# A change to a kernel

A Trainium2 kernel in raw Bass. Each change is traced through the code before it is run; then its result is given, and at the end why.

## The inputs

From the reference program:

~~~python
kernel_name = 'mk_prb_d2_jaxref_r8_0b889a'
~~~

The reference program's inputs, by name, type and shape:

~~~text
L0_attn_x: float32 [4, 512, 256]
L0_attn_Wz: float32 [256, 256]
L0_attn_bz: float32 [256]
L0_attn_Wn: float32 [256, 256]
L0_attn_bn: float32 [256]
L0_ffn_router_w: float32 [8, 256]
L0_ffn_gate_w: float32 [8, 256, 176]
L0_ffn_up_w: float32 [8, 256, 176]
L0_ffn_down_w: float32 [8, 176, 256]
L0_ffn_s_gate_w: float32 [256, 352]
L0_ffn_s_gate_b: float32 [352]
L0_ffn_s_up_w: float32 [256, 352]
L0_ffn_s_up_b: float32 [352]
L0_ffn_s_down_w: float32 [352, 256]
L0_ffn_s_down_b: float32 [256]
L1_attn_W_DKV_w: float32 [64, 256]
L1_attn_W_DKV_b: float32 [64]
L1_attn_W_UK_w: float32 [2048, 64]
L1_attn_W_UK_b: float32 [2048]
L1_attn_W_UV_w: float32 [2048, 64]
L1_attn_W_UV_b: float32 [2048]
L1_attn_W_KR_w: float32 [64, 128]
L1_attn_W_KR_b: float32 [64]
L1_attn_W_DQ_w: float32 [192, 256]
L1_attn_W_DQ_b: float32 [192]
L1_attn_W_UQ_w: float32 [2048, 192]
L1_attn_W_UQ_b: float32 [2048]
L1_attn_W_QR_w: float32 [64, 128]
L1_attn_W_QR_b: float32 [64]
L1_attn_W_O_w: float32 [256, 2048]
L1_attn_W_O_b: float32 [256]
L1_ffn_w_router: float32 [8, 256]
L1_ffn_wg: float32 [8, 640, 256]
L1_ffn_wu: float32 [8, 640, 256]
L1_ffn_wd: float32 [8, 256, 640]
L1_ffn_sg: float32 [2, 640, 256]
L1_ffn_su: float32 [2, 640, 256]
L1_ffn_sd: float32 [2, 256, 640]
~~~

## The kernel

This version passes the check below. Parts that the changes do not touch are left out, as marked.

~~~python
from contextlib import ExitStack
import concourse.bass as bass
from concourse import mybir
F32 = mybir.dt.float32
F32R = mybir.dt.float32r
I32 = mybir.dt.int32
U32 = mybir.dt.uint32
ALU = mybir.AluOpType
ACT = mybir.ActivationFunctionType
AX = mybir.AxisListType
P = 128
BATCH, SEQ, DIM = 4, 512, 256
TOKENS = BATCH * SEQ
NT = TOKENS // P
TPC = SEQ // P
KD = DIM // P
E = 8
TOPK = 2
MAX_TILES = (TOPK * TOKENS + E * (P - 1)) // P
# ... lines 20 to 25 stand in the diff
S0 = [128, 128, 96]
I1 = 640
C1 = 128
NSH = 2
def split_passes(a, b):
    return [(a[0], b[0]), (a[1], b[0]), (a[0], b[1])]
class Ctx:
    kept, phase = [], []
    def __init__(self, nc, stack):
        self.nc, self.stack = nc, stack
    def sb(self, name, shape, dt=F32):
        t = self.stack.enter_context(self.nc.sbuf_tensor(name, shape, dt))
        return t
    def sem(self, name):
        keep = name.startswith(("out_stored", "scattered", "gathered", "weights_in"))
        s = self.nc.alloc_semaphore(name=name)
        (self.kept if keep else self.phase).append(s)
        return s
def chain(engine, sem):
    count = [0]
    def link(ins):
        count[0] += 1
        ins.then_inc(sem, 1)
        engine.wait_ge(sem, count[0])
    return link
class NormRoute:
    def __init__(self, c, L):
        self.xn = c.sb(f"xn{L}", [P, NT, DIM])
        self.stats = c.sb(f"stats{L}", [P, NT, 6])
        self.mv = c.sb(f"mv{L}", [P, NT, 2])
        self.varp = c.sb(f"varp{L}", [P, NT])
        self.std = c.sb(f"std{L}", [P, NT])
        self.rstd = c.sb(f"rstd{L}", [P, NT])
        self.newton = c.sb(f"newton{L}", [P, NT])
        self.probs = c.sb(f"probs{L}", [P, NT, E])
        self.rexp = c.sb(f"rexp{L}", [P, NT, E])
        self.rmax = c.sb(f"rmax{L}", [P, NT])
        self.rden = c.sb(f"rden{L}", [P, NT])
        self.best = c.sb(f"best{L}", [P, TOPK, NT])
        self.besti = c.sb(f"besti{L}", [P, TOPK, NT])
        self.pick = c.sb(f"pick{L}", [P, TOPK, NT, E])
        self.cand = c.sb(f"cand{L}", [P, NT, E])
        self.mask = c.sb(f"mask{L}", [P, E, NT], F32R)
        self.tot = c.sb(f"tot{L}", [P, E, NT])
        self.rank = c.sb(f"rank{L}", [P, E, NT])
        self.cum = c.sb(f"cum{L}", [P, E, NT])
        self.slotf = c.sb(f"slotf{L}", [P, E, NT])
        self.over = c.sb(f"over{L}", [P, E, NT])
        self.ntile = c.sb(f"ntile{L}", [P, E])
        self.ctile = c.sb(f"ctile{L}", [P, E])
        self.base = c.sb(f"base{L}", [P, E])
        self.slotx = c.sb(f"slotx{L}", [P, TOPK, NT])
        self.tcmp = c.sb(f"tcmp{L}", [1, MAX_TILES, E - 1])
        self.teid = c.sb(f"teid{L}", [1, MAX_TILES])
# ... lines 80 to 103 left out
def norm_route_tensor(pe, G, n, ps):
    for g in range(PAIRS):
# ... lines 106 to 108 left out
        for k in range(KD):
            for j in range(2):
                last = pe.transpose(ps[:, g % 4, k * 256 + j * P:k * 256 + j * P + P],
                                    n.xn[:, 2 * g + j, k * P:(k + 1) * P], G.ident[:, :])
# ... lines 113 to 141 left out
def norm_route_vector(dve, G, n, ps, x, x_landed, softmax):
# ... lines 143 to 147 left out
    for t in range(NT):
        if x_landed is not None and t % TPC == 0:
            dve.wait_ge(x_landed[t // TPC], 16)
# ... lines 151 to 163 left out
    for t in range(NT):
        dve.tensor_scalar(n.xn[:, t, :], x[:, t, :], n.mv[:, t, 0:1], n.rstd[:, t:t + 1],
# ... lines 166 to 190 left out
    for r in range(TOPK):
# ... lines 192 to 205 left out
    for r in range(TOPK):
# ... lines 207 to 225 left out
    for r in range(TOPK):
# ... lines 227 to 230 left out
    link(dve.tensor_tensor(n.tcmp[:, :, :], G.tiota[:, :].unsqueeze(2).to_broadcast([1, MAX_TILES, E - 1]),
                           n.ctile[0:1, 0:E - 1].unsqueeze(1).to_broadcast([1, MAX_TILES, E - 1]), ALU.is_ge))
    link(dve.tensor_reduce(n.teid[:, :], n.tcmp[:, :, :], AX.X, ALU.add))
    dve.tensor_copy(G.eid[:, :], n.teid[:, :]).then_inc(n.eid_ready, 1)
def scatter_gpsimd(pool, G, n, sorted_x):
    for r in range(TOPK):
        pool.wait_ge(n.slots_ready, r + 1)
        for t in range(NT):
            pool.wait_ge(n.xn_ready, t + 1)
            pool.indirect_dma_start(sorted_x[:, :], bass.IndirectOffsetOnAxis(ap=G.slot[:, r, t:t + 1], axis=0),
                                    n.xn[:, t, :], None).then_inc(n.scattered, 16)
class Routed:
    def __init__(self, c, L, hidden, rows, banks):
        self.L, self.I, self.rows, self.n = L, hidden, rows, hidden // rows
# ... lines 245 to 263 left out
        self.y_up = c.sem(f"r{L}_y_up")
        self.y_stored = [c.sem(f"r{L}_y_stored{u}") for u in range(2)]
FIRST, LOOPS = 3, (MAX_TILES - 5) // 2
def tile_steps(engine, step):
    for k in range(FIRST):
        step(0, k)
    with engine.Fori(0, LOOPS) as i:
        step(i, FIRST)
        step(i, FIRST + 1)
    for t in range(FIRST + 2 * LOOPS, MAX_TILES):
        step(0, t)
def exists(i, k):
    return not isinstance(i, int) or 0 <= 2 * i + k < MAX_TILES
def rsync(sp, R, sorted_x, sorted_y, first):
# ... lines 278 to 283 left out
    def store(i, k):
        row = P * (2 * i + k)
        row = row if isinstance(i, int) else sp.snap(row)
        sp.wait_ge(R.y_up, 2 * i + (k + 1))
        sp.dma_start(sorted_y[bass.ds(row, P), :], R.y[:, k % 2, :]).then_inc(R.y_stored[k % 2], 16)
# ... lines 289 to 293 left out
    sp.wait_ge(first[0], first[1])
# ... lines 295 to 297 left out
    for t in range(MAX_TILES - 3, MAX_TILES):
        store(0, t)
    for u in range(2):
        sp.wait_ge(R.y_stored[u], 16 * ((MAX_TILES + 1 - u) // 2))
def rtensor(pe, G, R, W, ps, eid_ready, weights_landed):
# ... lines 303 to 313 left out
    def gate_up(i, k):
# ... lines 315 to 320 left out
        for b in range(R.banks):
            for d in range(KD):
                last = pe.matmul(ps[:, R.gates[k % 2] + b, 0:R.width], R.xT[:, k % 2, d * P:(d + 1) * P],
                                 W[:, bass.ds(at + (d * wide + b * R.width), R.width)],
# ... lines 325 to 334 left out
    def down(i, k):
# ... lines 336 to 338 left out
        if k >= 1:
            pe.wait_ge(R.y_up, 2 * i + k)
        for c in range(R.n):
            last = pe.matmul(ps[:, 7, 0:DIM], R.hT[:, k % 2, c * P:(c + 1) * P],
                             W[0:R.rows, bass.ds(at + (down0 + c * DIM), DIM)], start=(c == 0), stop=(c == R.n - 1))
# ... lines 344 to 361 left out
    down(0, MAX_TILES - 1)
def rscalar(act, R, ps):
# ... lines 364 to 368 left out
        act.wait_ge(R.gu_done, 2 * i + (k + 1))
        src = ps[:, R.gates[k % 2], 0:R.I] if R.banks == 1 else ps[:, 0:gw, 0:R.width]
        dst = R.silu[:, k % 2, :]
        dst = dst if R.banks == 1 else dst.rearrange("p (b w) -> p b w", b=gw)
        act.activation(dst, src, ACT.Silu).then_inc(R.silu_done, 1)
    def y_up(i, k):
        act.wait_ge(R.dn_done, 2 * i + (k + 1))
        if k >= 2:
            act.wait_ge(R.y_stored[k % 2], 16 * i + 16 * (k // 2))
        act.activation(R.y[:, k % 2, :], ps[:, 7, 0:DIM], ACT.Copy).then_inc(R.y_up, 1)
    def step(i, k):
        if exists(i, k + 2):
            x_up(i, k + 2)
        if R.banks > 1 and exists(i, k - 1):
            y_up(i, k - 1)
        if exists(i, k + 1):
            silu(i, k + 1)
        if R.banks == 1 and exists(i, k - 1):
            y_up(i, k - 1)
    x_up(0, 0)
    x_up(0, 1)
    silu(0, 0)
    tile_steps(act, step)
    y_up(0, MAX_TILES - 1)
def rvector(dve, R, ps):
    gw = R.banks // 2 if R.banks > 1 else 1
    def h(i, k):
        dve.wait_ge(R.silu_done, 2 * i + (k + 1))
        s = R.silu[:, k % 2, :]
        up = ps[:, R.gates[k % 2], R.I:2 * R.I] if R.banks == 1 else ps[:, gw:2 * gw, 0:R.width]
        dst, s = (R.h[:, :], s) if R.banks == 1 else (
            R.h[:, :].rearrange("p (b w) -> p b w", b=gw), s.rearrange("p (b w) -> p b w", b=gw))
        dve.tensor_tensor(dst, up, s, ALU.mult).then_inc(R.h_done, 1)
    def h_up(i, k):
        dve.wait_ge(R.h_tr, 2 * i + (k + 1))
        n = min(R.n, 4)
        if R.n > 4:
            dve.tensor_copy(R.hT[:, k % 2, 4 * P:R.n * P], ps[0:R.rows, 6, 0:(R.n - 4) * P])
        dve.tensor_copy(R.hT[:, k % 2, 0:n * P], ps[0:R.rows, 5, 0:n * P]).then_inc(R.h_up, 1)
    def step(i, k):
        h_up(i, k)
        if exists(i, k + 1):
            h(i, k + 1)
    h(0, 0)
    tile_steps(dve, step)
def gather_gpsimd(pool, G, R, sorted_y, first, second, gathered):
    for u in range(2):
        pool.wait_ge(R.y_stored[u], 16 * ((MAX_TILES + 1 - u) // 2))
    for t in range(NT):
        for r, dst in enumerate((first, second)):
# ... lines 419 to 427 stand in the diff
        dve.scalar_tensor_tensor(out=acc[:, t, :], in0=second[:, t, :], scalar=G.weight[:, 1, t:t + 1],
                                 in1=acc[:, t, :], op0=ALU.mult, op1=ALU.add).then_inc(summed, 1)
class LoopChain:
    def __init__(self, engine, sem, i, per):
        self.engine, self.sem, self.i, self.per, self.k = engine, sem, i, per, 0
    def __call__(self, ins):
        self.k += 1
        ins.then_inc(self.sem, 1)
        self.engine.wait_ge(self.sem, self.per * self.i + self.k)
    def close(self):
        assert self.k == self.per
def split_gpsimd(pool, raw, hi, lo, landed, steps, count):
    if landed is not None:
        pool.wait_ge(landed, 16)
    pool.tensor_copy(hi, raw).then_inc(steps, 1)
    pool.wait_ge(steps, count + 1)
    pool.tensor_tensor(lo, raw, hi, ALU.subtract).then_inc(steps, 1)
    return count + 2
def make_constants(nc, c, G):
    G.ident = c.sb("ident", [P, P])
    G.tri = c.sb("tri", [P, P])
    G.upper = c.sb("upper", [P, P], F32R)
    G.ones = c.sb("ones", [P, P], F32R)
    G.fones = c.sb("fones", [P, NT])
    G.zeros = c.sb("zeros", [P, DIM])
    G.eiota_i = c.sb("eiota_i", [P, NT, E], I32)
    G.eiota = c.sb("eiota", [P, NT, E])
    G.mult_i = c.sb("mult_i", [P, NT], I32)
    G.mult128 = c.sb("mult128", [P, NT])
    G.tiota_i = c.sb("tiota_i", [1, MAX_TILES], I32)
    G.tiota = c.sb("tiota", [1, MAX_TILES])
    G.weight = c.sb("weight", [P, TOPK, NT])
    G.slot = c.sb("slot", [P, TOPK, NT], U32)
    G.eid = c.sb("eid", [1, MAX_TILES], I32)
    filled, made = c.sem("filled"), c.sem("made")
    with nc.Block() as block:
        @block.gpsimd
        def _(pool):
            pool.memset(G.ident[:, :], 0.0).then_inc(filled, 1)
            pool.memset(G.tri[:, :], 1.0).then_inc(filled, 1)
            pool.memset(G.ones[:, :].bitcast(F32), 1.0).then_inc(filled, 1)
            pool.memset(G.fones[:, :], 1.0).then_inc(filled, 1)
            pool.memset(G.zeros[:, :], 0.0).then_inc(filled, 1)
            pool.iota(G.eiota_i[:, :, :], [[0, NT], [1, E]], base=0, channel_multiplier=0).then_inc(filled, 1)
            pool.iota(G.mult_i[:, :], [[P, NT]], base=0, channel_multiplier=0).then_inc(filled, 1)
            pool.iota(G.tiota_i[:, :], [[1, MAX_TILES]], base=0, channel_multiplier=0).then_inc(filled, 1)
            pool.wait_ge(filled, 8)
            pool.affine_select(out=G.ident[:, :], in_=G.ident[:, :], compare_op=ALU.not_equal, fill=1.0, base=0,
                               pattern=[[-1, P]], channel_multiplier=1).then_inc(made, 1)
            pool.affine_select(out=G.tri[:, :], in_=G.tri[:, :], compare_op=ALU.is_gt, fill=0.0, base=0,
                               pattern=[[1, P]], channel_multiplier=-1).then_inc(made, 1)
            pool.tensor_copy(G.eiota[:, :, :], G.eiota_i[:, :, :]).then_inc(made, 1)
            pool.tensor_copy(G.mult128[:, :], G.mult_i[:, :]).then_inc(made, 1)
            pool.tensor_copy(G.tiota[:, :], G.tiota_i[:, :]).then_inc(made, 1)
            pool.wait_ge(made, 5)
            pool.tensor_copy(G.upper[:, :], G.tri[:, :]).then_inc(made, 1)
            pool.wait_ge(made, 6)
def layer0(nc, G, ps, A, sorted_x, sorted_y, x_dram):
    with ExitStack() as stack:
        c = Ctx(nc, stack)
        n = NormRoute(c, 0)
# ... lines 489 to 494 stand in the diff
            (KD * (2 * DIM + 2 * SI0), KD * (2 * DIM + 2 * SI0) + len(S0) * DIM, len(S0))))
        z, keep, s = (raw[:, i * KD * SEQ:(i + 1) * KD * SEQ].rearrange("p (k c) -> p k c", k=KD) for i in range(3))
        gw_hi, gw_lo = (c.sb(f"gru_{s}", [P, KD, 2 * DIM], F32R) for s in ("hi", "lo"))
        gb, gbn, gb05 = c.sb("gru_b", [P, 4]), c.sb("gru_nb", [P, 2]), c.sb("gru_b05", [P, 2])
        su_hi, su_lo = (c.sb(f"sgu_{s}", [P, KD, 2 * SI0], F32R) for s in ("hi", "lo"))
        sd_hi, sd_lo = (c.sb(f"sd_{s}", [P, len(S0), DIM], F32R) for s in ("hi", "lo"))
        sb = c.sb("sgu_b", [P, 2 * len(S0)])
        db, db_hi, db_lo = (c.sb(f"db_{s}", [1, DIM], d) for s, d in (("w", F32), ("hi", F32R), ("lo", F32R)))
        h = c.sb("gru_h", [P, KD, SEQ])
        hf = c.sb("sh_h", [P, len(S0), SEQ])
        hs_hi, hs_lo = (c.sb(f"sh_{s}", [P, len(S0), SEQ], F32R) for s in ("hi", "lo"))
        x_landed = [c.sem(f"x_landed{i}") for i in range(BATCH)]
        (gw_in, gb_in, su_in, sd_in, sb_in, db_in, experts_in, zeroed, wsplit, gru_free, gru_mm, gates_done, gru_chain,
         gru_h, gate_done, up_done, silu_done, hf_done, hhi_done, hs_split, htr_done, down_done, bias_ready, summed) = (
            c.sem(f"{s}_0") for s in ("gw_in", "gb_in", "su_in", "sd_in", "sb_in", "db_in", "experts_in", "zeroed", "wsplit",
                              "gru_free", "gru_mm", "gates_done", "gru_chain", "gru_h", "gate_done", "up_done",
                              "silu_done", "hf_done", "hhi_done", "hs_split", "htr_done", "down_done", "bias_ready",
                              "summed"))
        gathered = [c.sem(f"gathered0_{g}") for g in range(BATCH)]
        GATE, UP = [6, 4, 6], [7, 5, 7]
        acc_flat = G.acc[:, :, :].rearrange("p t d -> p (t d)")
        x_flat = x[:, :, :].rearrange("p t d -> p (t d)")
        ps_flat = ps[:, :, :].rearrange("p b c -> p (b c)")
        CHUNK = TPC * DIM
        with nc.Block() as block:
            @block.sync
            def _(sp):
                for i in range(BATCH):
                    sp.dma_start(x[:, i * TPC:(i + 1) * TPC, :],
                                 x_dram[i * SEQ:(i + 1) * SEQ, :].rearrange("(t p) d -> p t d", p=P)
                                 ).then_inc(x_landed[i], 16)
                sp.dma_start(n.rw[:, :, :], A["L0_router"]).then_inc(n.rw_landed, 16)
                sp.dma_start(gw[:, :, :], A["gru_w"]).then_inc(gw_in, 16)
                sp.dma_start(gb[:, :], A["gru_b"]).then_inc(gb_in, 16)
                sp.dma_start(su[:, :, :], A["s0_gu"]).then_inc(su_in, 16)
                sp.dma_start(sd[:, :, :], A["s0_d"]).then_inc(sd_in, 16)
                sp.dma_start(sb[:, :], A["s0_b"]).then_inc(sb_in, 16)
                sp.dma_start(db[:, :], A["s0_db"]).then_inc(db_in, 16)
                sp.dma_start(sorted_x.rearrange("(p a) d -> p a d", p=P),
                             G.zeros[:, :].unsqueeze(1).to_broadcast([P, MAX_TILES, DIM])).then_inc(zeroed, 16)
                sp.dma_start(W[:, :], A["e0"]).then_inc(experts_in, 16)
                rsync(sp, R, sorted_x, sorted_y, (n.scattered, 16 * TOPK * NT))
            @block.gpsimd
            def _(pool):
                k = split_gpsimd(pool, gw[:, :, :], gw_hi[:, :, :], gw_lo[:, :, :], gw_in, wsplit, 0)
                k = split_gpsimd(pool, su[:, :, :], su_hi[:, :, :], su_lo[:, :, :], su_in, wsplit, k)
                k = split_gpsimd(pool, sd[:, :, :], sd_hi[:, :, :], sd_lo[:, :, :], sd_in, wsplit, k)
# ... lines 542 to 553 stand in the diff
                            w2 = [w[:, k, m * P:(m + 1) * P] for w in (gw_hi, gw_lo)]
                            x2 = [a[:, k, bass.ds(SEQ * i, SEQ)] for a in (G.xT_hi, G.xT_lo)]
                            for q, (a, b) in enumerate(split_passes(w2, x2)):
                                last = pe.matmul(ps[:, m, :], a, b, start=(k == 0 and q == 0),
                                                 stop=(k == KD - 1 and q == 2))
                        last.then_inc(gru_mm, 1)
                    for ci, rows in enumerate(S0):
                        if ci == 2:
                            pe.wait_ge(hf_done, 3 * i + 1)
                        for part, bank, done in ((0, GATE[ci], gate_done), (SI0, UP[ci], up_done)):
                            for k in range(KD):
                                w2 = [w[:, k, part + ci * P:part + ci * P + rows] for w in (su_hi, su_lo)]
                                x2 = [a[:, k, bass.ds(SEQ * i, SEQ)] for a in (G.xT_hi, G.xT_lo)]
                                for q, (a, b) in enumerate(split_passes(w2, x2)):
                                    last = pe.matmul(ps[0:rows, bank, :], a, b, start=(k == 0 and q == 0),
                                                     stop=(k == KD - 1 and q == 2))
                            last.then_inc(done, 1)
                    pe.wait_ge(gru_h, 2 * i + 2)
                    pe.wait_ge(hf_done, 3 * i + 2)
                    for j in range(TPC):
                        for e in range(KD):
                            last = pe.transpose(ps[:, 4 + j // 2, (j % 2) * DIM + e * P:(j % 2) * DIM + (e + 1) * P],
                                                h[:, e, j * P:(j + 1) * P], G.ident[:, :])
                    last.then_inc(htr_done, 1)
                    pe.wait_ge(hs_split, 3 * i + 3)
                    for j in range(TPC):
                        out = ps[:, j // 2, (j % 2) * DIM:(j % 2 + 1) * DIM]
                        pe.matmul(out, G.ones[0:1, :], db_hi[:, :], start=True, stop=False)
                        pe.matmul(out, G.ones[0:1, :], db_lo[:, :], start=False, stop=False)
                        for ci, rows in enumerate(S0):
                            h2 = [a[0:rows, ci, j * P:(j + 1) * P] for a in (hs_hi, hs_lo)]
                            w2 = [w[0:rows, ci, :] for w in (sd_hi, sd_lo)]
# ... lines 586 to 600 stand in the diff
                                       ).then_inc(gates_done, 1)
                        act.activation(keep[:, e, :], ps[:, e, :], ACT.Sigmoid, bias=gbn[:, e:e + 1], scale=-1.0
                                       ).then_inc(gates_done, 1)
                    for e in range(KD):
                        act.wait_ge(gru_mm, 4 * i + (e + 3))
                        act.activation(s[:, e, :], ps[:, KD + e, :], ACT.Sigmoid, bias=gb[:, KD + e:KD + e + 1]
                                       ).then_inc(gates_done, 1)
                    def silu(ci):
                        rows = S0[ci]
                        act.wait_ge(gate_done, 3 * i + (ci + 1))
                        act.activation(hf[0:rows, ci, :], ps[0:rows, GATE[ci], :], ACT.Silu,
                                       bias=sb[0:rows, ci:ci + 1]).then_inc(silu_done, 1)
                    def round_h(ci):
                        rows = S0[ci]
                        act.wait_ge(hf_done, 3 * i + (ci + 1))
                        act.activation(hs_hi[0:rows, ci, :], hf[0:rows, ci, :], ACT.Copy).then_inc(hhi_done, 1)
                    silu(0)
                    silu(1)
                    round_h(0)
# ... lines 620 to 626 stand in the diff
                norm_route_vector(dve, G, n, ps, x, x_landed, True)
                dve.wait_ge(gb_in, 16)
                dve.wait_ge(sb_in, 16)
# ... lines 630 to 636 stand in the diff
                        link(dve.scalar_tensor_tensor(out=s[:, e, :], in0=ps[:, KD + e, :], scalar=gb05[:, e:e + 1],
                                                      in1=s[:, e, :], op0=ALU.add, op1=ALU.max))
                        link(dve.tensor_tensor(z[:, e, :], z[:, e, :], s[:, e, :], ALU.mult))
                        dve.tensor_tensor_scan(h[:, e, :], keep[:, e, :], z[:, e, :], 0.5, ALU.mult,
                                               ALU.add).then_inc(gru_h, 1)
                    def shared(ci):
                        rows = S0[ci]
                        dve.wait_ge(up_done, 3 * i + (ci + 1))
                        dve.wait_ge(silu_done, 3 * i + (ci + 1))
                        dve.scalar_tensor_tensor(out=hf[0:rows, ci, :], in0=ps[0:rows, UP[ci], :],
                                                 scalar=sb[0:rows, 3 + ci:4 + ci], in1=hf[0:rows, ci, :],
                                                 op0=ALU.add, op1=ALU.mult).then_inc(hf_done, 1)
                    def rest(ci):
                        rows = S0[ci]
                        dve.wait_ge(hhi_done, 3 * i + (ci + 1))
                        dve.tensor_tensor(hs_lo[0:rows, ci, :], hf[0:rows, ci, :], hs_hi[0:rows, ci, :],
                                          ALU.subtract).then_inc(hs_split, 1)
                    gru(0)
                    shared(0)
                    gru(1)
                    shared(1)
                    rest(0)
                    shared(2)
                    rest(1)
                    rest(2)
                    dve.wait_ge(htr_done, i + 1)
                    link(dve.tensor_tensor(acc_flat[:, bass.ds(CHUNK * i, CHUNK)], ps_flat[:, 4 * 512:6 * 512],
                                           x_flat[:, bass.ds(CHUNK * i, CHUNK)], ALU.add))
                    dve.wait_ge(down_done, i + 1)
# ... lines 666 to 674 stand in the diff
        n = NormRoute(c, 1)
        NC = I1 // C1
        wide, down0, stride = 2 * I1, KD * 2 * I1, KD * 2 * I1 + NC * DIM
        raw = c.sb("s1_raw", [P, stride])
        w_hi, w_lo = c.sb("s1_hi", [P, stride], F32R), c.sb("s1_lo", [P, stride], F32R)
        hf = c.sb("s1_h", [P, 2, SEQ])
        hs_hi, hs_lo = c.sb("s1_hs_hi", [P, NC, SEQ], F32R), c.sb("s1_hs_lo", [P, NC, SEQ], F32R)
        (raw_in, wsplit, round_done, up_done, gate_done, silu_done, hf_done, hhi_done, hs_split, down_done,
         acc_free) = (c.sem(f"{s}_1") for s in (
             "raw_in", "wsplit", "round_done", "up_done", "gate_done", "silu_done", "hf_done",
             "hhi_done", "hs_split", "down_done", "acc_free"))
        half = stride // 2
        with nc.Block() as block:
            @block.sync
            def _(sp):
                sp.dma_start(n.rw[:, :, :], A["L1_router"]).then_inc(n.rw_landed, 16)
                sp.dma_start(raw[:, :], A["s1"][:, 0, :]).then_inc(raw_in, 16)
                sp.wait_ge(wsplit, 2)
                sp.dma_start(raw[:, :], A["s1"][:, 1, :]).then_inc(raw_in, 16)
            @block.gpsimd
            def _(pool):
                split_gpsimd(pool, raw[:, :], w_hi[:, :], w_lo[:, :], raw_in, wsplit, 0)
                scatter_gpsimd(pool, G, n, sorted_x)
                pool.wait_ge(n.scattered, 16 * TOPK * NT)
            def down(pe, i, ci):
                if ci == 0:
                    pe.wait_ge(acc_free, i + 1)
                pe.wait_ge(hs_split, NC * i + (ci + 1))
                for t in range(TPC):
                    h2 = [a[:, ci, t * P:(t + 1) * P] for a in (hs_hi, hs_lo)]
                    w2 = [w[:, down0 + ci * DIM:down0 + (ci + 1) * DIM] for w in (w_hi, w_lo)]
                    for q, (a, b) in enumerate(split_passes(h2, w2)):
                        last = pe.matmul(ps[:, 4 + t, 0:DIM], a, b, start=(ci == 0 and q == 0),
                                         stop=(ci == NC - 1 and q == 2))
                return last
            @block.tensor
            def _(pe):
                norm_route_tensor(pe, G, n, ps)
                for j in range(NSH):
                    pe.wait_ge(wsplit, 2 + 2 * j)
                    with pe.Fori(j * BATCH, (j + 1) * BATCH) as i:
                        for ci in range(NC):
                            pe.wait_ge(hf_done, NC * i + (ci + 1))
                            for part, bank, done in ((0, 2 * (ci % 2), gate_done), (I1, 2 * (ci % 2) + 1, up_done)):
                                for k in range(KD):
                                    at = k * wide + part + ci * P
                                    w2 = [w[:, at:at + P] for w in (w_hi, w_lo)]
                                    x2 = [a[:, k, bass.ds(SEQ * i - SEQ * BATCH * j, SEQ)]
                                          for a in (G.xT_hi, G.xT_lo)]
                                    for q, (a, b) in enumerate(split_passes(w2, x2)):
# ... lines 725 to 731 left out
                pe.wait_ge(acc_free, NSH * BATCH + 1)
            @block.scalar
            def _(act):
                norm_route_scalar(act, G, n, ps, False)
                for j in range(NSH):
                    if j > 0:
                        act.wait_ge(down_done, j * BATCH)
# ... lines 739 to 741 left out
                    with act.Fori(j * BATCH, (j + 1) * BATCH) as i:
# ... lines 743 to 757 left out
            def _(dve):
                dve.sem_inc(acc_free, 1)
                dve.sem_inc(hf_done, 2)
                norm_route_vector(dve, G, n, ps, G.acc, None, False)
                for j in range(NSH):
# ... lines 763 to 769 left out
                    with dve.Fori(j * BATCH, (j + 1) * BATCH) as i:
# ... lines 771 to 785 left out
                        tiles = G.acc[:, bass.ds(TPC * i - TPC * BATCH * j, TPC), :]
                        dve.tensor_tensor(tiles, ps[:, 4:8, 0:DIM], tiles, ALU.add).then_inc(acc_free, 1)
def layer1_routed(nc, G, ps, A, sorted_x, sorted_y, W):
    with ExitStack() as stack:
        c = Ctx(nc, stack)
        R = Routed(c, 1, I1, C1, 4)
        weights_in, ready = c.sem("weights_in"), c.sem("ready")
        with nc.Block() as block:
            @block.sync
            def _(sp):
                rsync(sp, R, sorted_x, sorted_y, (ready, 1))
            @block.gpsimd
            def _(pool):
                pool.sem_inc(ready, 1)
                for e in range(E):
                    pool.dma_start(W[:, e * R.stride:(e + 1) * R.stride],
# ... lines 802 to 804 left out
            def _(pe):
                rtensor(pe, G, R, W, ps, ready, weights_in)
# ... lines 807 to 818 left out
def attention(nc, G, ps, A, sorted_y, out_dram, stored):
    with ExitStack() as stack:
# ... lines 821 to 829 left out
        with ExitStack() as first:
            f = Ctx(nc, first)
# ... lines 832 to 842 left out
        v1 = c.sb("v1", [P, TPC, P], F32R)
        v0 = c.sb("v0", [P, TPC, P], F32R)
        qb = c.sb("qb", [P, NT, HEADS])
        G.U = (U_hi, U_lo)
        project_latents(nc, G, ps, cq, ckv, vall, v1, v0, qb, onesrow, obias, (dq_hi, dq_lo), (dk_hi, dk_lo), dq_b, dk_b)
        attend(nc, c, G, ps, sorted_y, out_dram, stored, (N_hi, N_lo), M, cq, ckv, vall, v1, v0, qb)
# ... lines 849 to 933 left out
def project_latents(nc, G, ps, cq, ckv, vall, v1, v0, qb, onesrow, obias, dq, dk, dq_b, dk_b):
    with ExitStack() as stack:
# ... lines 936 to 943 left out
        with nc.Block() as block:
            @block.tensor
            def _(pe):
                pe.matmul(ps[:, 4, 0:DIM], onesrow[:, :], obias[:, :], start=True, stop=True).then_inc(ob_mm, 1)
                for b in range(BATCH + 1):
                    if b < BATCH:
# ... lines 950 to 964 left out
                    if b >= 1:
                        a, bank = b - 1, 4 * ((b - 1) % 2)
                        pe.wait_ge(ckv_lo, a + 1)
                        for part in range(2):
                            for t in range(TPC):
# ... lines 970 to 975 left out
                        for t in range(TPC):
# ... lines 977 to 984 left out
            def _(act):
                act.wait_ge(ob_mm, 1)
                act.activation(obias_all[:, :], ps[:, 4, 0:DIM], ACT.Copy).then_inc(ob_up, 1)
                for b in range(BATCH + 1):
                    if b < BATCH:
# ... lines 990 to 997 left out
                    if b >= 1:
                        a, bank = b - 1, 4 * ((b - 1) % 2)
                        act.wait_ge(tr_mm, 2 * a + 1)
                        act.activation(vall[:, 0, a * TPC:(a + 1) * TPC, :],
                                       ps[:, bank + 3, :].rearrange("p (t c) -> p t c", t=TPC)[:, :, 0:KVC], ACT.Copy
                                       ).then_inc(vall_hi, 1)
            @block.vector
            def _(dve):
                for b in range(BATCH + 1):
                    if b < BATCH:
# ... lines 1008 to 1017 left out
                    if b >= 1:
                        a, bank = b - 1, 4 * ((b - 1) % 2)
                        dve.wait_ge(tr_mm, 2 * a + 2)
                        dve.tensor_copy(vall[:, 1, a * TPC:(a + 1) * TPC, :],
                                        ps[:, bank + 2, :].rearrange("p (t c) -> p t c", t=TPC)[:, :, 0:KVC]
                                        ).then_inc(vall_lo, 1)
                        dve.wait_ge(qb_mm, b)
                        dve.tensor_copy(qb[:, a * TPC:(a + 1) * TPC, :],
                                        ps[:, bank, 0:TPC * HEADS].rearrange("p (t h) -> p t h", t=TPC)
                                        ).then_inc(qb_up, 1)
            @block.gpsimd
            def _(pool):
# ... lines 1030 to 1033 left out
                for b in range(BATCH):
# ... lines 1035 to 1038 left out
                    tiles = G.acc[:, b * TPC:(b + 1) * TPC, :]
                    pool.tensor_tensor(tiles, tiles, obias_all[:, :].unsqueeze(1).to_broadcast([P, TPC, DIM]), ALU.add
                                       ).then_inc(ob_add, 1)
                    pool.wait_ge(ob_add, b + 1)
def attend(nc, c, G, ps, sorted_y, out_dram, stored, N, M, cq, ckv, vall, v1, v0, qb):
    ckc = [c.sb(f"ckc_{s}", [P, SEQ], F32R) for s in ("hi", "lo")]
    qs = c.sb("qs", [P, 4, SEQ], F32R)
    mx, full, shift = c.sb("mx", [P, TPC]), c.sb("full", [P, TPC]), c.sb("shift", [P, 2, TPC])
    diag = c.sb("diag", [P, 2, TPC, P], F32R)
# ... lines 1048 to 1051 left out
    index, wfix = c.sb("index", [P, TOPK, TPC], U32), c.sb("wfix", [P, TOPK, TPC])
    rows = c.sb("rows", [P, TOPK, TPC, DIM])
    (ckc_hi, ckc_lo, v1_up, v0_up, qp_mm, q_hi, q_lo, mx_mm, mx_done, full_done, shift_done, diag_done, st_mm,
     exps, lo_a, lo_b, pv_mm, drained, inverted, normed, op_mm, oadd, fixed, gathered, summed) = (
         c.sem(f"{s}_at") for s in (
             "ckc_hi", "ckc_lo", "v1_up", "v0_up", "qp_mm", "q_hi", "q_lo", "mx_mm", "mx_done", "full_done",
             "shift_done", "diag_done", "st_mm", "exps", "lo_a", "lo_b", "pv_mm", "drained", "inverted", "normed",
             "op_mm", "oadd", "fixed", "gathered", "summed"))
# ... lines 1060 to 1062 left out
    ROUTED = TOPK * TPC
    def heads(b, h):
        return HEADS * b + h
    def sequences(engine, step, tail):
        for s in range(LEAD):
            step(0, s, False)
        with engine.Fori(0, BATCH - 1) as b:
            for s in range(LEAD, HEADS + LEAD):
                step(b, s, False)
        for s in range(LEAD, HEADS + 1):
            step(BATCH - 1, s, True)
        tail(BATCH - 1)
# ... lines 1075 to 1080 left out
    with nc.Block() as block:
        @block.sync
        def _(sp):
            for b in range(BATCH):
                sp.wait_ge(oadd, 2 * b + 2)
                sp.dma_start(out_dram.rearrange("(t p) d -> p t d", p=P)[:, b * TPC:(b + 1) * TPC, :],
                             G.acc[:, b * TPC:(b + 1) * TPC, :]).then_inc(stored, 16)
            sp.wait_ge(stored, 16 * BATCH)
        @block.gpsimd
        def _(pool):
            def make_diag(b, h):
                pool.wait_ge(shift_done, heads(b, h + 1))
                pool.tensor_tensor(diag[:, h % 2, :, :], G.ident[:, :].unsqueeze(1).to_broadcast([P, TPC, P]),
                                   shift[:, h % 2, :].unsqueeze(2).to_broadcast([P, TPC, P]), ALU.mult
# ... lines 1095 to 1101 left out
            def step(b, s, last):
                k = s % HEADS
                if k == 0 and s < HEADS or s == HEADS and not last:
                    here = b + s // HEADS
                    if s == HEADS:
                        pool.wait_ge(summed, ROUTED * b + ROUTED)
                    pool.tensor_copy(index[:, :, :], G.slot[:, :, bass.ds(TPC * here, TPC)]).then_inc(fixed, 1)
                    pool.tensor_copy(wfix[:, :, :], G.weight[:, :, bass.ds(TPC * here, TPC)]).then_inc(fixed, 1)
# ... lines 1110 to 1112 left out
                if k < ROUTED and not (last and s >= HEADS):
                    r, j = k % TOPK, k // TOPK
                    pool.indirect_dma_start(rows[:, r, j, :], None, sorted_y[:, :],
                                            bass.IndirectOffsetOnAxis(ap=index[:, r, j:j + 1], axis=0)
                                            ).then_inc(gathered, 16)
# ... lines 1118 to 1135 left out
        def _(pe):
            def q_proj(b, p, first=False):
                if not first:
# ... lines 1139 to 1149 left out
            def maxima(b, h, half, first=False):
                if half == 0:
                    pe.wait_ge(q_lo, heads(b, h + 1))
                if not first:
# ... lines 1154 to 1159 left out
            def scores(b, h, half, first=False):
# ... lines 1161 to 1165 left out
                if not first:
# ... lines 1167 to 1174 left out
            def values(b, h, half, first=False):
                if half == 0:
                    if not first:
# ... lines 1178 to 1182 left out
                for i in range(HALF):
# ... lines 1184 to 1186 left out
                    for q, (u, v) in enumerate(((v1, p_hi), (v1, p_lo), (v0, p_hi))):
                        done = pe.matmul(ps[:, PVB, :], u[:, t, :], v[:, half, cols],
                                         start=(t == 0 and q == 0), stop=(t == TPC - 1 and q == 2))
# ... lines 1190 to 1202 left out
            def step(b, s, last):
                here, more, first = not (last and s >= HEADS), not (last and s + 1 >= HEADS), begins(b) and s == 0
                if more:
                    maxima(b, s + 1, 0)
                if not first:
                    values(b, s - 1, 0, begins(b) and s == 1)
                if here:
                    scores(b, s, 0, first)
                if more:
                    maxima(b, s + 1, 1)
                if not first:
# ... lines 1214 to 1216 left out
                if here:
                    scores(b, s, 1, first)
# ... lines 1219 to 1231 left out
        def _(act):
# ... lines 1233 to 1240 left out
            def fix_values(here):
                act.activation(v1[:, :, 0:KVC], vall[:, 0, bass.ds(TPC * here, TPC), :].bitcast(F32), ACT.Copy
# ... lines 1243 to 1274 left out
                    q_up(b, (s + 3) // 2)
            q_up(0, 0)
            q_up(0, 1)
            fix_keys(0)
            fix_values(0)
            sequences(act, step, nothing)
        @block.vector
        def _(dve):
            def q_rest(b, p):
                for r in range(2):
                    h = 2 * p + r
                    dve.wait_ge(q_hi, heads(b, h + 1))
                    dve.tensor_tensor(qs[KVC:P, h % 4, :], ps[r * KVC:(r + 1) * KVC, QB, :],
                                      qs[0:KVC, h % 4, :], ALU.subtract).then_inc(q_lo, 1)
            def fix_keys(here):
                dve.tensor_copy(ckc[1][:, :], ckv[1][:, bass.ds(SEQ * here, SEQ)]).then_inc(ckc_lo, 1)
            def fix_values(here):
                dve.tensor_copy(v0[:, :, 0:KVC], vall[:, 1, bass.ds(TPC * here, TPC), :]).then_inc(v0_up, 1)
            def row_max(b, h, half):
                dve.wait_ge(mx_mm, 2 * HEADS * b + (2 * h + half + 1))
                dve.tensor_reduce(mx[:, 2 * half:2 * half + 2], ps[:, 0:2, :], AX.X, ALU.max).then_inc(mx_done, 1)
            def row_shift(b, h):
                bias = qb[:, bass.ds(TPC * (b + h // HEADS), TPC), h % HEADS]
                dve.wait_ge(mx_done, 2 * HEADS * b + (2 * h + 2))
                dve.tensor_tensor(full[:, :], mx[:, :], bias, ALU.add).then_inc(full_done, 1)
                dve.wait_ge(full_done, heads(b, h + 1))
                dve.tensor_tensor(shift[:, h % 2, :], bias, full[:, :], ALU.subtract).then_inc(shift_done, 1)
            def invert(b, s):
                p, half = normalised(s)
                dve.wait_ge(drained, 2 * HEADS * b + 4 * (p + 1))
                part = den[:, p % 2, half * HC:(half + 1) * HC]
                dve.reciprocal(part, part).then_inc(inverted, 1)
            def add_output(b, half):
                dve.wait_ge(op_mm, 2 * b + (half + 1))
                dve.wait_ge(summed, ROUTED * b + ROUTED)
                tiles = G.acc[:, bass.ds(TPC * b + 2 * half, 2), :].rearrange("p t d -> p (t d)")
                dve.tensor_tensor(tiles, ps[:, QB, :], tiles, ALU.add).then_inc(oadd, 1)
            def add_routed(b, k):
                r, j = k % TOPK, k // TOPK
                tile = G.acc[:, bass.ds(TPC * b + j, 1), :].rearrange("p a d -> p (a d)")
                dve.wait_ge(gathered, 16 * ROUTED * b + 16 * ROUTED)
                if r > 0:
                    dve.wait_ge(summed, ROUTED * b + k)
                dve.scalar_tensor_tensor(out=tile, in0=rows[:, r, j, :], scalar=wfix[:, r, j:j + 1], in1=tile,
                                         op0=ALU.mult, op1=ALU.add).then_inc(summed, 1)
            def step(b, s, last):
                here, more = not (last and s >= HEADS), not (last and s + 1 >= HEADS)
                if more:
                    row_max(b, s + 1, 0)
                if s == HEADS + 3:
# ... lines 1325 to 1331 stand in the diff
                    row_shift(b, s + 1)
                if s == HEADS and not last:
                    dve.wait_ge(pv_mm, heads(b, HEADS))
                    fix_values(b + 1)
# ... lines 1336 to 1341 stand in the diff
                if s == HEADS + 3:
                    add_output(b, 1)
                if ROUTED <= s < 2 * ROUTED:
                    add_routed(b, s - ROUTED)
            def tail(b):
                invert(b, HEADS + 1)
                invert(b, HEADS + 2)
                add_output(b, 0)
                add_output(b, 1)
            q_rest(0, 0)
            q_rest(0, 1)
            fix_keys(0)
            fix_values(0)
            row_max(0, 0, 0)
            row_max(0, 0, 1)
            row_shift(0, 0)
            sequences(dve, step, tail)
def program(nc, A, x_dram, out_dram):
    sorted_x = nc.dram_tensor("sorted_x", (SLOTS, DIM), F32, kind="Internal").ap()
    sorted_y = nc.dram_tensor("sorted_y", (SLOTS, DIM), F32, kind="Internal").ap()
    class G:
        pass
    with ExitStack() as stack:
        Ctx.kept, Ctx.phase = [], []
        c = Ctx(nc, stack)
        ps = stack.enter_context(nc.psum_tensor("ps", [P, 8, 512], F32))
        stored = c.sem("out_stored")
        G.acc = c.sb("acc", [P, NT, DIM])
        G.xT_hi = c.sb("xT_hi", [P, KD, TOKENS], F32R)
        G.xT_lo = c.sb("xT_lo", [P, KD, TOKENS], F32R)
        make_constants(nc, c, G)
        layer0(nc, G, ps, A, sorted_x, sorted_y, x_dram)
        layer1_shared(nc, G, ps, A, sorted_x)
        stride1 = KD * 2 * I1 + (I1 // C1) * DIM
        with nc.sbuf_tensor("experts1", [P, E * stride1], F32) as W:
            layer1_routed(nc, G, ps, A, sorted_x, sorted_y, W)
        nc.clear_and_free_semaphores(Ctx.phase)
        nc.all_engine_barrier()
        attention(nc, G, ps, A, sorted_y, out_dram, stored)
def kernel(**inputs):
    import numpy as np
    import concourse.bacc as bacc
    from concourse.bass_utils import run_bass_kernel_spmd
    a = {k: np.asarray(v) for k, v in inputs.items()}
    def rows(w, p=P):
        return w.reshape(-1, p, w.shape[-1]).transpose(1, 0, 2)
    def cols(v):
        out = np.zeros((-(-v.size // P), P), v.dtype)
        out.reshape(-1)[:v.size] = v
        return out.T
# ... lines 1392 to 1441 left out
    return r.results[0]["out"].reshape(BATCH, SEQ, DIM)
~~~

## The check

Each version is built for the chip and then run in the instruction-level simulator with its race detector on. The run must end, and the outputs must be finite and agree with the reference within bounds. A version can fail by a data race, a semaphore race, a deadlock, NaN or inf, wrong values, a read of memory that it has not written, or a refusal by the build. The simulator fills memory that was never written with NaN and refuses most reads of bytes that still belong to an earlier tile. The race detector takes semaphore waits and drains, with what follows from them, as order. Queue order serves between TensorE's matmuls and transposes, except in the row-tile case below; on another engine it does not order a compute instruction's write after an earlier compute instruction's read, whatever the distance. It also counts as data races, when nothing orders them, two engines on one PSUM bank and 32-partition quadrant, reads included; two matmuls from different row tiles of one tiling mode into one bank and quadrant; and two Pool instructions in which different Q7 cores both read or both write the same 16 partitions, the cores being counted from each operand's start partition. A wait on an engine's compute instruction covers its earlier compute instructions. Most reads of SBUF or PSUM bytes last written under another tensor's name are refused, padding included.

## Change 1, to the kernel above

~~~diff
--- before.py
+++ after.py
@@ -20,6 +20,7 @@
 SLOTS = MAX_TILES * P
 EPS = 1e-5
 PAIRS = NT // 2
+EARLY = BATCH // 2
 I0 = 176
 C0 = 88
 SI0 = 352
@@ -419,9 +420,10 @@
             pool.indirect_dma_start(dst[:, t, :], None, sorted_y[:, :],
                                     bass.IndirectOffsetOnAxis(ap=G.slot[:, r, t:t + 1], axis=0)
                                     ).then_inc(gathered[t // TPC], 16)
-def combine_vector(dve, G, acc, first, second, gathered, summed):
-    for t in range(NT):
-        dve.wait_ge(gathered[t // TPC], 16 * TOPK * TPC)
+def combine_vector(dve, G, acc, first, second, gathered, summed, added, g):
+    dve.wait_ge(gathered[g], 16 * TOPK * TPC)
+    dve.wait_ge(added, g + 2)
+    for t in range(g * TPC, (g + 1) * TPC):
         dve.scalar_tensor_tensor(out=acc[:, t, :], in0=first[:, t, :], scalar=G.weight[:, 0, t:t + 1],
                                  in1=acc[:, t, :], op0=ALU.mult, op1=ALU.add).then_inc(summed, 1)
         dve.wait_ge(summed, 2 * t + 1)
@@ -489,6 +491,7 @@
         R = Routed(c, 0, I0, C0, 1)
         x = c.sb("x", [P, NT, DIM])
         W = c.sb("experts0", [P, E * R.stride])
+        first, second = n.xn, W[:, 0:NT * DIM].rearrange("p (t d) -> p t d", d=DIM)
         raw = c.sb("raw", [P, KD * (2 * DIM + 2 * SI0) + len(S0) * DIM])
         gw, su, sd = (raw[:, a:b].rearrange("p (k c) -> p k c", k=k) for a, b, k in (
             (0, KD * 2 * DIM, KD), (KD * 2 * DIM, KD * (2 * DIM + 2 * SI0), KD),
@@ -542,12 +545,12 @@
                 k = split_gpsimd(pool, db[:, :], db_hi[:, :], db_lo[:, :], db_in, wsplit, k)
                 pool.wait_ge(zeroed, 16)
                 scatter_gpsimd(pool, G, n, sorted_x)
-                gather_gpsimd(pool, G, R, sorted_y, n.xn, x, gathered)
+                gather_gpsimd(pool, G, R, sorted_y, first, second, gathered)
             @block.tensor
             def _(pe):
                 norm_route_tensor(pe, G, n, ps)
                 pe.wait_ge(wsplit, 8)
-                with pe.Fori(0, BATCH) as i:
+                def sequence(i):
                     pe.wait_ge(gru_free, i + 1)
                     for m in range(4):
                         for k in range(KD):
@@ -586,15 +589,19 @@
                             for q, (a, b) in enumerate(split_passes(h2, w2)):
                                 last = pe.matmul(out, a, b, start=False, stop=(ci == 2 and q == 2))
                     last.then_inc(down_done, 1)
-                pe.wait_ge(gru_free, BATCH + 1)
+                with pe.Fori(0, EARLY) as i:
+                    sequence(i)
+                pe.wait_ge(gru_free, EARLY + 1)
                 pe.wait_ge(experts_in, 16)
                 rtensor(pe, G, R, W, ps, n.eid_ready, None)
+                for i in range(EARLY, BATCH):
+                    sequence(i)
             @block.scalar
             def _(act):
                 norm_route_scalar(act, G, n, ps, True)
                 act.wait_ge(bias_ready, 2)
                 act.wait_ge(sb_in, 16)
-                with act.Fori(0, BATCH) as i:
+                def sequence(i):
                     for e in range(KD):
                         act.wait_ge(gru_mm, 4 * i + (e + 1))
                         act.activation(z[:, e, :], ps[:, e, :], ACT.Sigmoid, bias=gb[:, e:e + 1]
@@ -620,7 +627,11 @@
                     silu(2)
                     round_h(1)
                     round_h(2)
+                with act.Fori(0, EARLY) as i:
+                    sequence(i)
                 rscalar(act, R, ps)
+                for i in range(EARLY, BATCH):
+                    sequence(i)
             @block.vector
             def _(dve):
                 dve.sem_inc(gru_free, 1)
@@ -630,7 +641,7 @@
                 dve.tensor_scalar(gbn[:, :], gb[:, 0:2], -1.0, None, ALU.mult).then_inc(bias_ready, 1)
                 dve.tensor_scalar(gb05[:, :], gb[:, 2:4], 0.5, None, ALU.add).then_inc(bias_ready, 1)
                 dve.wait_ge(bias_ready, 2)
-                with dve.Fori(0, BATCH) as i:
+                def sequence(i):
                     link = LoopChain(dve, gru_chain, i, 5)
                     def gru(e):
                         dve.wait_ge(gates_done, 6 * i + (5 + e))
@@ -666,9 +677,14 @@
                     dve.tensor_tensor(acc_flat[:, bass.ds(CHUNK * i, CHUNK)], ps_flat[:, 0:2 * 512],
                                       acc_flat[:, bass.ds(CHUNK * i, CHUNK)], ALU.add).then_inc(gru_free, 1)
                     link.close()
+                with dve.Fori(0, EARLY) as i:
+                    sequence(i)
                 rvector(dve, R, ps)
-                dve.wait_ge(gru_free, BATCH + 1)
-                combine_vector(dve, G, G.acc, n.xn, x, gathered, summed)
+                sequence(EARLY)
+                combine_vector(dve, G, G.acc, first, second, gathered, summed, gru_free, 0)
+                sequence(EARLY + 1)
+                for g in range(1, BATCH):
+                    combine_vector(dve, G, G.acc, first, second, gathered, summed, gru_free, g)
 def layer1_shared(nc, G, ps, A, sorted_x):
     with ExitStack() as stack:
         c = Ctx(nc, stack)
@@ -1325,7 +1341,7 @@
                     add_output(b, 0)
                 if s % 2 == 0 and s > 0 and not (last and (s + 2) // 2 >= HP):
                     q_rest(b, (s + 2) // 2)
-                if s >= 3:
+                if s >= 3 and s % 2 == 1:
                     invert(b, s)
                 if more:
                     row_max(b, s + 1, 1)
@@ -1336,6 +1352,8 @@
                 if here:
                     dve.wait_ge(exps, 4 * HEADS * b + (4 * s + 2))
                     dve.tensor_tensor(p_lo[:, 0, :], pf[:, 0, :], p_hi[:, 0, :], ALU.subtract).then_inc(lo_a, 1)
+                if s >= 3 and s % 2 == 0:
+                    invert(b, s)
                 if s == HEADS - 1 and not last:
                     dve.wait_ge(st_mm, 2 * HEADS * b + 2 * HEADS)
                     fix_keys(b + 1)
~~~

### Trace

1. The hunks in order.
 - Constants: `EARLY = BATCH // 2` = 2.
 - `combine_vector`: works on one group `g`, and waits on `gathered[g]` and on `added` (`gru_free`) at `g + 2`.
 - `first, second = n.xn, W[:, 0:NT * DIM]...`: a new view of `experts0`. The gather's second target moves from `x` to that view.
 - Tensor: `sequence(i)` runs for 0 and 1 in a `Fori`, then `rtensor`, then for 2 and 3. The wait before `rtensor` drops from `BATCH + 1` to `EARLY + 1`. Banks 0 to 7 are touched.
 - Scalar: the same split around `rscalar`.
 - Vector: the same split around `rvector`, with `combine_vector(…, 0)` between sequences 2 and 3 and groups 1 to 3 after them.
 - Attention: `invert` at even `s` moves behind the `lo_a` subtraction.

2. Does the view of `W` fit, and is it free when written? In layer 0, `I0 = 176` and `C0 = 88`, so R.n = 2. The view ends at 16 × 256 = 4096 floats. One expert needs KD·2·176 + 2·256 = 704 + 512 = 1216 floats (stride is not printed, but the down slices and gate widths imply this), and eight make 9728. It fits.
 `gather_gpsimd` first waits for `R.y_stored[u]` at 16 × ((39 + 1 − u) // 2), that is 320 and 304, which is all 39 tiles. Each store follows `y_up`, which follows `dn_done` from the last `down`, so every TensorE read of `W` precedes the gather's write. The name stays `experts0`. Closed by the `pool.wait_ge(R.y_stored[u], …)` line.

3. Is `n.xn` still read when gathered into? The scatters read it. `rsync` waits `(n.scattered, 16 * TOPK * NT)` on sync before loading sorted rows, and the stores come after that. The transposes of `xn` come before `rtensor` on TensorE and are covered by `dn_done`. `x` now stays intact for the `x_flat` reads of sequences 2 and 3, which is why the target moved.

4. `gru_free` values. `dve.sem_inc(gru_free, 1)` gives 1; each sequence adds 1, so the values after sequences 0, 1, 2, 3 are 2, 3, 4, 5. `combine_vector` with g = 0 waits 2, g = 1 waits 3, g = 3 waits 5. Each is met by the increment of the sequence that wrote that part of `acc`. `summed` reaches 2t + 1 and onward in the order t = 0..15, as the groups run in order. The counts agree.

5. Can the new engine order block? TensorE runs 0, 1, routed, 2, 3. Scalar matches. Vector runs 0, 1, `rvector`, 2, combine 0, 3. Combine 0 waits on `gathered[0]`, which needs the routed stores; those need the routed `y_up`, which Scalar issues before its sequence 2. Sequence 3 on TensorE waits `gru_free` at 4, given by Vector's sequence 2, ahead of combine 0. No cycle appears.
 `LoopChain` with an integer i = 2 waits 5·2 + k, which continues the loop's counts of 10.

6. Entry into `rtensor` after sequence 1. `pe.wait_ge(gru_free, EARLY + 1)` waits for 3, the last Vector read of banks 0 and 1 in sequence 1. That add follows its reads of 4 and 5, `shared` and `gru`. Scalar's reads of the sequence are covered by `gates_done` and `silu_done`, on which Vector waited. The entry is ordered.

7. Exit from `rtensor` into `sequence(2)` is new: formerly nothing of layer 0 on TensorE followed it. Its last line is `down(0, MAX_TILES - 1)`, tile 38, which writes `ps[:, 7, 0:DIM]`. Inside, `if k >= 1: pe.wait_ge(R.y_up, 2 * i + k)` waits for `y_up` = 38, meaning tiles 0 to 37 have been read out. Tile 38's own read cannot be waited for there, because it waits on `dn_done` of this very matmul group.
 The reader is Scalar: `act.wait_ge(R.dn_done, 39)`, then `act.activation(R.y[:, 0, :], ps[:, 7, 0:DIM], ACT.Copy).then_inc(R.y_up, 1)`, issued by `y_up(0, MAX_TILES - 1)` at the end of `rscalar`.

8. What does TensorE do next? `sequence(2)` starts with `pe.wait_ge(gru_free, 3)`. That was already met before `rtensor`. It then writes banks 0 to 3: 4 × 2 × 3 = 24 matmuls. Next comes `for ci, rows in enumerate(S0)`. For ci = 0 the guard `if ci == 2: pe.wait_ge(hf_done, 3 * i + 1)` does not apply. `GATE[0]` = 6 takes six matmuls and `UP[0]` = 7 takes the following six, `pe.matmul(ps[0:rows, bank, :], …)` with rows = 128 and 512 columns.
 So bank 7 in all four quadrants is written with no wait since `down(38)`, while Scalar's copy out of bank 7 is ordered only after that `down`.

9. Could some other wait order that copy before the write? Between `down(38)` and the bank-7 matmul the only TensorE wait is `gru_free` ≥ 3. Vector raised it to 3 in sequence 1, before `rvector`, so it knows nothing of tile 38. `R.y_up` = 39 is awaited by sync's `store`, not by TensorE. Scalar being ahead in its own queue gives TensorE nothing. The loop of `tile_steps` ended before tiles 37 and 38 were stepped, so its back edge gives nothing either. The thirty matmuls in front are time, not order.
 By the Trainium skill's page on PSUM, a TensorE write and a ScalarE access to one bank and quadrant must be semaphore-guarded, or they can collide. This pair is unguarded.

10. Other banks at that exit. Banks 0 to 3, 5 and 6: `down(38)` needs `hT`, made by Vector's `h_up` from bank 5 after `h`, itself after `silu`. R.n = 2, so `h_up` does not touch bank 6. The wait lines of `down` on `h_up` are left out, as are the transposes' banks; this adds nothing to the finding.

11. Attention. The even `invert` still runs once per s, only later in the same step. It waits on `drained` at 2·HEADS·b + 4·(p + 1).

12. Weighing. The buffers, counts and waits of the gather and combine hold. The fault is the unordered reuse of bank 7: TensorE's `UP[0]` matmuls in `sequence(2)` against Scalar's final `y_up` of tile 38. It is independent of the data, and no order covers it on any schedule. The forecast is a data race, a PSUM conflict reported in layer 0.

Verdict before the run: it fails with a data race (chance of passing: 6 in 100).

### Result

The version failed with a data race.

~~~text
PsumBankConflict: PSUM bank conflict (core 0): PE WRITE(ps) and the earlier Activation READ(ps) both use PSUM bank 7, partitions 0-31, and nothing orders them: the earlier instruction is Activation instruction #151 and engine PE is only synchronized with Activation instructions through #150.
Prior Instruction I-1564 : ACT Activation wait:S[r0_y_stored0]>=304 out=[dt.float32@y0_set:[[512, 128], [1, 256]]] in=[dt.float32@ps_set+3584:[[4096, 128], [1, 256]], 0, 1, 0] func=ActivationFunctionType.Copy  update:S[r0_y_up]++1
Current Instruction I-1221 :  PE Matmult out=[dt.float32@ps_set+3584:[[4096, 128], [1, 512]]] in=[dt.float32r@xT_hi_set+1024:[[4096, 128], [1, 512]], dt.float32r@sgu_hi_set+352:[[1408, 128], [1, 128]]] start_tensor_calc=True stop_tensor_calc=False tile_size=(128, 128) tile_position=(0, 0) 
~~~

## Trying a fix

Steps 7 to 9 found this: I-1221 is the `UP[0]` matmul of `sequence(2)`, and Activation #151 (I-1564) is tile 38's copy out of bank 7. TensorE is ordered only through #150. It needs `R.y_up` at `MAX_TILES`, 39, after `rtensor`.

~~~diff
--- before.py
+++ after.py
@@ -595,4 +595,5 @@
                 pe.wait_ge(experts_in, 16)
                 rtensor(pe, G, R, W, ps, n.eid_ready, None)
+                pe.wait_ge(R.y_up, MAX_TILES)
                 for i in range(EARLY, BATCH):
                     sequence(i)
~~~

The copy of tile 38 raises `R.y_up` to 39, so its bank 7 read, and Scalar's earlier reads, precede `sequence(2)`. The wait cannot block: Scalar issues that copy before its own `sequence(2)`, and it needs only `dn_done` at 39 and `y_stored[0]` at 304, neither of which depends on later TensorE work. Vector's last reads are likely covered through `down`. The remaining risk is the moved even `invert`, whose consumers are partly left out. Chance of passing: 87 in 100.

The patched version passed the check.

The pass confirms that awaiting the copy of tile 38 removes the race and that the wait causes no deadlock in the simulator; the patched version was not run on a chip. The patch cures the fault by a real order. It gives up the overlap of that copy with the 30 matmuls ahead of the first `UP[0]` matmul. The moved `invert` passed with the rest, not tested alone.

## Why change 1 failed

The check counts two engines on one PSUM bank and 32-partition quadrant as a race unless something orders them, reads included. Before the change every sequence preceded `rtensor`, so nothing of layer 0 followed it on TensorE and the last copy had no later TensorE write of that block to meet.

The Trainium skill's PSUM page says hardware does not arbitrate such a collision: error 1004 and wrong data. The hazard is real on a chip, though thirty matmuls may hide it.

The trace in hindsight. Steps 7 to 9 decided it: the guard reaching only 38, the bank-7 matmul of `sequence(2)`, and the lack of any wait for 39.

One phrase is false. Step 8: "with no wait since `down(38)`". One wait stands there, `gru_free` ≥ 3, which step 8 itself quotes and step 9 counts; it orders nothing new.

The other counts recompute: 39 tiles, 320 and 304, 9728 floats, 24 matmuls, `gru_free` 2 to 5. Steps 10 and 11 rested partly on left-out lines. The patched version's pass settles, for the simulator, the doubts on the other banks, the moved `invert` and the gather into `experts0`.

To carry over. When work is moved behind a pipelined stage on TensorE, check that the last access by another engine to each bank and quadrant of the stage is ordered, by a wait or by what follows from one, before TensorE writes there again. A guard inside the stage that waits for the previous tile does not by itself cover the final tile.
